# A change to a kernel

A Trainium2 kernel in raw Bass. Each change is traced through the code before it is run; then its result is given, and at the end why.

## The inputs

From the reference program:

~~~python
kernel_name = 'mk_sandwich_d1_jaxref_r8_36f747'
~~~

The reference program's inputs, by name, type and shape:

~~~text
L0_attn_x: float32 [16, 256, 128]
L0_attn_Wqkv: float32 [384, 128]
L0_attn_bqkv: float32 [384]
L0_attn_Wout: float32 [128, 128]
L0_attn_bout: float32 [128]
L0_attn_Wimp: float32 [1, 128]
L0_attn_bimp: float32 [1]
L0_attn_Walpha: float32 [16, 128]
L0_attn_balpha: float32 [16]
L0_attn_spike_threshold: float32 []
L0_attn_log_k: float32 [16]
L0_attn_qk_scale: float32 []
L0_ffn_Wr: float32 [8, 128]
L0_ffn_W1: float32 [8, 128, 512]
L0_ffn_b1: float32 [8, 512]
L0_ffn_Wo: float32 [512, 128]
L0_ffn_bo: float32 [128]
L0_ffn_gamma: float32 [128]
L0_ffn_beta: float32 [128]
~~~

## The kernel

This version passes the check below. Parts that the changes do not touch are left out, as marked.

~~~python
from contextlib import ExitStack
from math import factorial
import concourse.bass as bass
from concourse import mybir
ALU = mybir.AluOpType
ACT = mybir.ActivationFunctionType
F32 = mybir.dt.float32
F16 = mybir.dt.float16
BF16 = mybir.dt.bfloat16
AX = mybir.AxisListType.X
ds = bass.ds
P = 128
LN_EPS = 1e-5
FFN_EPS = 1e-12
M_MIN = 1.00000095367431640625
HS = 16.0
MASKED = -1e30
def sandwich(nc, x, w_all, b_all, wout, bout, thr, log_k, qk_scale, wr, w1, b1, wo, bo, gamma, beta, out):
    N, C = x.shape
    H = log_k.shape[1]
    D = C // H
    NE, _, FI = w1.shape
    NP_ = w_all.shape[1]
    NT = N // P
    TB = 2
    NB = NT // TB
    FC = FI // P
    QI, KI, VI, II, AI = 0, C, 2 * C, 3 * C, 3 * C + 1
    G4 = 4
    NG = NT // G4
    CH = 1024
    CHUNKS = [(0, (0, 1), (0, 1, 2, 3)), (0, (2, 3), (0, 1, 2, 3)), (1, (0, 1), (0, 1)),
              (1, (2, 3), (0, 1)), (1, (0, 1), (2, 3)), (1, (2, 3), (2, 3))]
    NC_ = len(CHUNKS)
    HALVES = 2 * NC_
    YW = H // 2 * (D + 1)
    def heads_of(c):
        tt, rows, quads = CHUNKS[c]
        width = P * (tt + 1)
        got = []
        for bank, r in enumerate(rows):
            for n, g in enumerate(quads):
                got.append((4 * g + r, bank * 512 + n * width, width))
        return got
    ctx = ExitStack()
    with ctx:
        def sb(name, shape, dt=F32):
            return ctx.enter_context(nc.sbuf_tensor(name, shape, dt))
        def ps(name, shape, dt=F32):
            return ctx.enter_context(nc.psum_tensor(name, shape, dt))
        def sem(name):
            return ctx.enter_context(nc.semaphore(name))
        xin = sb("xin", [P, NT, C])
        yatt = xin
        big = sb("big", [P, NT * NP_])
# ... lines 56 to 73 left out
        ident = sb("ident", [P, P])
# ... lines 75 to 79 left out
        st6 = sb("st6", [P, NT, 6])
        mu = sb("mu", [P, NT])
        var = sb("var", [P, NT])
        tmp = sb("tmp", [P, 2, NT])
        nmr = sb("nmr", [P, NT])
        zaf = za[:, :, :, :].rearrange("p a c n -> p (a c n)")
        zbf = zb[:, :, :].rearrange("p c n -> p (c n)")
# ... lines 87 to 101 left out
        w1s = big[:, 0:NE * FI].rearrange("p (e f) -> p e f", e=NE)
# ... lines 103 to 106 left out
        o += C
        wrs = big[:, o:o + NE]
        o += NE
        b1s = big[0:NE, o:o + FI]
        o += FI
        bouts, bos, gams, bets = (big[:, o + n * C:o + (n + 1) * C] for n in range(4))
        o += 4 * C
        xte = big[:, o:o + 2 * G4 * P].rearrange("p (u n) -> p u n", u=2)
        o += 2 * G4 * P
        gel = big[:, o:o + FC * G4 * P].rearrange("p (k n) -> p k n", k=FC)
        o += FC * G4 * P
        oht = big[0:NE, o:o + 2 * G4 * P].rearrange("e (u n) -> e u n", u=2)
        o += 2 * G4 * P
        assert o <= NT * NP_
        GC = G4 * C
        x1 = zaf[:, 0:NT * C].rearrange("p (t n) -> p t n", n=C)
        br = zaf[:, NT * C:2 * NT * C].rearrange("p (t n) -> p t n", n=C)
# ... lines 124 to 127 left out
        hts = ytr
        lg = zbf[:, 4 * GC:4 * GC + G4 * NE].rearrange("p (t e) -> p t e", e=NE)
        lgm = zbf[:, 4 * GC + 64:4 * GC + 64 + G4]
        eqr = zbf[:, 4 * GC + 128:4 * GC + 128 + G4 * NE].rearrange("p (t e) -> p t e", e=NE)
        eqm = zbf[:, 4 * GC + 192:4 * GC + 192 + G4]
        oh = zbf[:, 5 * GC:5 * GC + 2 * G4 * NE].rearrange("p (u t e) -> p u t e", u=2, t=G4)
        ohb = zbf[:, 5 * GC + 64:5 * GC + 64 + G4 * NE].bitcast(BF16).rearrange("p (u t e) -> p u t e", u=2, t=G4)
        rank = zbf[:, 4 * GC + 256:4 * GC + 256 + NE]
        score = [ps(f"score{n}", [P, CH]) for n in range(2)]
        tra = [ps(f"tra{n}", [P, 512]) for n in range(2)]
        bld = ps("bld", [P, 8 * P], F16)
        yps = ps("yps", [P, 512])
        bldf = bld[:, :].bitcast(F32)
# ... lines 141 to 179 left out
        wc_in = sem("wc_in")
# ... lines 181 to 191 left out
        oh_ok = sem("oh_ok")
        oh_tr = sem("oh_tr")
        oht_ok = sem("oht_ok")
        mk_ps = sem("mk_ps")
        xe_ok = sem("xe_ok")
        xe_used = sem("xe_used")
        pre_ps = sem("pre_ps")
        gel_ok = sem("gel_ok")
        dn_ps = sem("dn_ps")
        yf_ok = sem("yf_ok")
        fin_ok = sem("fin_ok")
        out_ok = sem("out_ok")
        c_cp = sem("c_cp")
        hs_ok = sem("hs_ok")
        hln_ok = sem("hln_ok")
        tm_ps = sem("tm_ps")
        stat_c = sem("stat_c")
        root_c = sem("root_c")
        rstd_c = sem("rstd_c")
        nrm_ok = sem("nrm_ok")
        bn_ok = sem("bn_ok")
        dve_b = sem("dve_b")
        x1_ok = sem("x1_ok")
        oh_step = sem("oh_step")
        yr_ok = sem("yr_ok")
        gb_ok = sem("gb_ok")
        block = ctx.enter_context(nc.Block())
        seen = sem("seen")
        CONSTS = 10
        EUC, HYP = 0, 1
        @block.sync
        def _(sp):
            xv = x.rearrange("(t p) n -> p t n", p=P)
            sp.dma_start(xin[:, :, :], xv).then_inc(x_in, 16)
            sp.dma_start(wall[:, :], w_all).then_inc(wa_in, 16)
            sp.dma_start(ball[:, :], b_all.broadcast_to([P, NP_])).then_inc(wa_in, 16)
            sp.dma_start(lk[:, :], log_k.broadcast_to([P, H])).then_inc(cn_in, 16)
            sp.dma_start(sc1[:, 0:1], thr.broadcast_to([P, 1])).then_inc(cn_in, 16)
            sp.dma_start(sc1[:, 1:2], qk_scale.broadcast_to([P, 1])).then_inc(cn_in, 16)
            sp.wait_ge(v_ok, 2 * NB)
            sp.dma_start(wouts, wout).then_inc(wc_in, 16)
            sp.dma_start(bouts, bout.broadcast_to([P, C])).then_inc(wc_in, 16)
            sp.dma_start(wrs, wr).then_inc(wc_in, 16)
            sp.dma_start(w1s, w1.rearrange("e p f -> p e f")).then_inc(wc_in, 16)
            sp.dma_start(wos, wo.rearrange("(k p) n -> p k n", p=P)).then_inc(wc_in, 16)
            sp.dma_start(b1s, b1).then_inc(wc_in, 16)
            sp.dma_start(bos, bo.broadcast_to([P, C])).then_inc(wc_in, 16)
            sp.dma_start(gams, gamma.broadcast_to([P, C])).then_inc(wc_in, 16)
            sp.dma_start(bets, beta.broadcast_to([P, C])).then_inc(wc_in, 16)
            sp.wait_ge(t_ps, NB * HALVES)
            sp.dma_start(x1, xv).then_inc(xc_in, 16)
            ov = out.rearrange("(t p) n -> p t n", p=P)
            with sp.Fori(0, NG) as n:
                sp.wait_ge(fin_ok, n + 1)
                sp.dma_start(ov[:, ds(n * G4, G4), :], x1[:, ds(n * G4, G4), :]).then_inc(out_ok, 16)
            sp.wait_ge(out_ok, 16 * NG)
        def reuse(eng, signal, count):
            if not (isinstance(count, int) and count <= 0):
                eng.wait_ge(signal, count)
        def groups(eng, group):
            group(0, 0)
            group(1, 1)
            with eng.Fori(1, NG // 2) as i:
                group(i * 2, 0)
                group(i * 2 + 1, 1)
        def expert_groups(eng, group):
            group(0, 0)
            group(1, 1)
            with eng.Fori(1, NG // 2 - 1) as i:
                group(i * 2, 0)
                group(i * 2 + 1, 1)
            group(NG - 2, 0)
            group(NG - 1, 1, last=True)
        def items(prev, work):
            if prev and work:
                return [("floor", 0), ("floor", 1), ("mix", 0), ("floor", 2), ("floor", 3), ("mix", 1), ("floor", 4),
                        ("floor", 5), ("mix", 2), ("mix", 3), ("mix", 4), ("mix", 5)]
            return [("floor" if work else "mix", c) for c in range(NC_)]
        def steps(eng, step):
            step(0, 0, has_prev=False, has_two=False)
            step(1, 1, has_two=False)
            step(2, 0)
            with eng.Fori(0, (NB - 4) // 2) as i:
                step(i * 2 + 3, 1)
                step(i * 2 + 4, 0)
            step(NB - 1, 1, build=False)
            step(NB, 0, work=False, build=False)
        @block.gpsimd
        def _(pool):
# ... lines 281 to 295 left out
            TS = 13
# ... lines 297 to 301 left out
                def per_head(a):
                    return a.unsqueeze(3).broadcast_to([P, TB, H, D])
# ... lines 304 to 337 left out
            def factors(b, par, first):
                if not first:
                    pool.wait_ge(x_ok, (b - 1) * NC_)
                nc.gpsimd.tensor_copy(acb[:, par, :].rearrange("p (t h) -> p t h", h=H),
                                      acf[:, ds(b * TB, TB), :]).then_inc(v_ok, 1)
            def values(b, par, first):
                if not first:
                    pool.wait_ge(pv_ok, (b - 1) * HALVES)
                for t in range(TB):
                    last = nc.gpsimd.tensor_copy(
                        vone[:, par, t, :, 0:D],
                        proj[:, ds(b * TB + t, 1), VI:VI + C].rearrange("p a (h d) -> p (a h) d", d=D))
                last.then_inc(v_ok, 1)
            def subtract(b, par, c):
                tt = CHUNKS[c][0]
                pool.wait_ge(sc_ok, b * NC_ + c + 1)
                pool.sem_inc(seen)
                for h, col, width in heads_of(c):
                    v = za[:, par, c, col:col + width]
                    last = nc.gpsimd.tensor_scalar(v, v, -1.0, mxs[:, par, tt * H + h:tt * H + h + 1],
                                                   ALU.mult, ALU.add)
                last.then_inc(sub_ok, 1)
            def step(s, par, has_prev=True, has_two=True, work=True, build=True):
                if work:
                    factors(s, par, not has_prev)
                if build:
                    tokens(s + 1)
                for c in range(NC_):
                    if has_prev:
                        subtract(s - 1, 1 - par, c)
                    if work and c == 3:
                        values(s, par, not has_prev)
            tokens(0)
            steps(pool, step)
            def group1(n, u):
                pool.wait_ge(y_ok, NB)
                reuse(pool, c_tr, n)
                nc.gpsimd.tensor_copy(ycp[:, u, :].rearrange("p (t n) -> p t n", n=C),
                                      yatt[:, ds(n * G4, G4), :]).then_inc(c_cp, 1)
            groups(pool, group1)
            def group2(n, u):
                pool.wait_ge(hs_ok, n + 1)
                nc.gpsimd.tensor_copy(hln[:, ds(n * G4, G4), :],
                                      hs[:, u, :].rearrange("p (t n) -> p t n", n=C)).then_inc(hln_ok, 1)
            groups(pool, group2)
        @block.tensor
        def _(pe):
            pe.wait_ge(const_ok, CONSTS)
            pe.wait_ge(wa_in, 32)
            def group3(n, u):
                pe.wait_ge(xn_ok, n + 1)
                reuse(pe, xnt_ok, n)
                for k in range(G4):
                    last = nc.tensor.transpose(tra[u][:, k * P:(k + 1) * P], xn[:, u, k, :], ident[:, :])
                last.then_inc(xnt_ps, 1)
                pe.wait_ge(xnt_ok, n + 1)
                for k in range(G4):
                    reuse(pe, proj_ok, n * G4)
                    nc.tensor.matmul(score[k // 2][:, (k % 2) * 512:(k % 2) * 512 + NP_],
                                     xnt[:, u, k * P:(k + 1) * P], wall[:, :],
                                     start=True, stop=True).then_inc(proj_ps, 1)
            groups(pe, group3)
            def fill(b, kind, side, idx):
                pe.wait_ge(tok_ok, b + 1)
                pe.wait_ge(opd_ok, idx)
                for g in range(4):
                    for t in range(TB):
                        src = stk[:, t, 2 * side + kind, 4 * g:4 * g + 4, :, :].rearrange("p h s d -> p (h s d)")
                        last = nc.tensor.transpose(bld[:, (g * TB + t) * P:(g * TB + t + 1) * P], src, ident16[:, :])
                last.then_inc(fill_ok, 1)
# ... lines 408 to 444 left out
            def turn(b, par, c):
                pe.wait_ge(sub_ok, b * NC_ + c + 1)
                for j in range(2):
                    k = 2 * c + j
                    reuse(pe, exp_ok, b * HALVES + k - 1)
                    for n in range(4):
                        last = nc.tensor.transpose(tra[j][:, n * P:(n + 1) * P],
                                                   za[:, par, c, j * 512 + n * P:j * 512 + (n + 1) * P], ident[:, :])
                    last.then_inc(t_ps, 1)
# ... lines 454 to 474 left out
            def untangle(b, idx):
                pe.wait_ge(yev_ok, b + 1)
                pe.wait_ge(opd_ok, idx)
                for tt in range(TB):
                    for half in range(2):
                        last = nc.tensor.transpose(bldf[:, (tt * 2 + half) * YW:(tt * 2 + half + 1) * YW],
                                                   ysb[:, (half * TB + tt) * P:(half * TB + tt + 1) * P],
                                                   ident[0:YW, 0:YW])
                last.then_inc(ytr_ps, 1)
# ... lines 484 to 486 left out
                def prod(pos):
                    produce(s, par, work, has_prev, pos)
# ... lines 489 to 558 left out
            pe.wait_ge(y_ok, NB - 1)
            untangle(NB - 1, 4 * NB)
            pe.wait_ge(sc_ok, NB * NC_)
            pe.wait_ge(wc_in, 16 * 9)
            def group4(n, u):
                pe.wait_ge(c_cp, n + 1)
                reuse(pe, c_ev, n)
                for k in range(G4):
                    last = nc.tensor.transpose(tra[u][:, k * P:(k + 1) * P], ycp[:, u, k * P:(k + 1) * P], ident[:, :])
                last.then_inc(c_tr, 1)
                pe.wait_ge(c_ev, n + 1)
                reuse(pe, ao_ok, n)
                for k in range(G4):
                    last = nc.tensor.matmul(score[u][:, k * P:(k + 1) * P], ytr[:, u, k * P:(k + 1) * P], wouts,
                                            start=True, stop=True)
                last.then_inc(c_pj, 1)
            groups(pe, group4)
            pre_bank = [score[0][:, 0:512], score[0][:, 512:1024], score[1][:, 0:512], score[1][:, 512:1024]]
            def route(n, u):
                pe.wait_ge(hs_ok, n + 1)
                reuse(pe, oht_ok, n)
                for k in range(G4):
                    last = nc.tensor.transpose(bldf[:, k * P:(k + 1) * P], hs[:, u, k * P:(k + 1) * P], ident[:, :])
                last.then_inc(h_tr, 1)
                pe.wait_ge(h_ev, n + 1)
                for k in range(G4):
                    last = nc.tensor.matmul(bldf[:, k * NE:(k + 1) * NE], hts[:, u, k * P:(k + 1) * P], wrs,
                                            start=True, stop=True)
                last.then_inc(lg_ps, 1)
                pe.wait_ge(oh_ok, n + 1)
                for k in range(G4):
                    last = nc.tensor.transpose(bldf[0:NE, k * P:(k + 1) * P], oh[:, u, k, :], ident[:, :])
                last.then_inc(oh_tr, 1)
            def spread(n, u, e):
                if e < 2:
                    reuse(pe, xe_ok, n * NE)
                else:
                    pe.wait_ge(xe_ok, n * NE + e - 1)
                for k in range(G4):
                    last = nc.tensor.matmul(tra[e % 2][:, k * P:(k + 1) * P],
                                            ohb[:, u, k, e:e + 1].broadcast_to([P, P]), identb[:, :],
                                            start=True, stop=True)
                last.then_inc(mk_ps, 1)
            def up(n, u):
                pe.wait_ge(oht_ok, n + 1)
                spread(n, u, 0)
                spread(n, u, 1)
                for f in range(FC):
                    reuse(pe, gel_ok, n * FC)
                    nc.tensor.matmul(pre_bank[f], b1s[:, f * P:(f + 1) * P], oht[:, u, :], start=True, stop=False)
                for e in range(NE):
                    pe.wait_ge(xe_ok, n * NE + e + 1)
                    for f in range(FC):
                        last = nc.tensor.matmul(pre_bank[f], w1s[:, e, f * P:(f + 1) * P], xte[:, e % 2, :],
                                                start=False, stop=(e == NE - 1))
                        if e == NE - 1:
                            last.then_inc(pre_ps, 1)
                    if e < NE - 1:
# ... lines 617 to 619 left out
            def down(n):
                pe.wait_ge(gel_ok, (n + 1) * FC)
                reuse(pe, yf_ok, n)
                for k in range(G4):
                    for f in range(FC):
                        last = nc.tensor.matmul(yps[:, k * P:(k + 1) * P], gel[:, f, k * P:(k + 1) * P], wos[:, f, :],
                                                start=(f == 0), stop=(f == FC - 1))
                last.then_inc(dn_ps, 1)
            def expert_group(n, u, last=False):
                up(n, u)
                if not last:
                    route(n + 1, 1 - u)
                down(n)
            route(0, 0)
            expert_groups(pe, expert_group)
        @block.scalar
        def _(act):
            act.wait_ge(dve_a, 1)
            nc.scalar.activation(curv[:, 1, :], curv[:, 0, :], ACT.Exp).then_inc(act_a, 1)
            nc.scalar.activation(sc1[:, 2:3], sc1[:, 1:2], ACT.Exp, scale=-1.0).then_inc(act_a, 1)
            act.wait_ge(act_a, 1)
            nc.scalar.activation(curv[:, 2, :], curv[:, 1, :], ACT.Ln, bias=1.0).then_inc(act_a, 1)
            act.wait_ge(stat_ok, 1)
            nc.scalar.activation(nmr[:, :], var[:, :], ACT.Sqrt).then_inc(root_ok, 1)
            def group5(n, u):
                act.wait_ge(rstd_ok, 1)
                reuse(act, xnt_ps, n)
                for k in range(G4):
                    last = nc.scalar.activation(
                        xn[:, u, k, :], xin[:, ds(n * G4 + k, 1), :].rearrange("p a n -> p (a n)"), ACT.Identity,
                        scale=var[:, ds(n * G4 + k, 1)], bias=nmr[:, ds(n * G4 + k, 1)])
                last.then_inc(xn_ok, 1)
# ... lines 652 to 662 left out
            def evac(par, kind, side, idx):
                act.wait_ge(fill_ok, idx + 1)
                nc.scalar.activation(opd[:, par, 2 * side + kind, :, :].rearrange("p g n -> p (g n)"), bld[:, :],
                                     ACT.Copy).then_inc(opd_ok, 1)
            def log(s, par, c):
                act.wait_ge(z_ok, s * NC_ + c + 1)
                nc.scalar.activation(za[:, par, c, :], za[:, par, c, :], ACT.Ln).then_inc(l_ok, 1)
            def exps(b, c):
                for j in range(2):
                    k = 2 * c + j
                    act.wait_ge(t_ps, b * HALVES + k + 1)
                    reuse(act, pv_ok, b * HALVES + k - 3)
                    nc.scalar.activation(pt[:, k % 4, :], tra[j][:, :], ACT.Exp, scale=-1.0).then_inc(exp_ok, 1)
            def feature_y(b):
                act.wait_ge(pv_ok, (b + 1) * HALVES)
                reuse(act, ytr_ps, b)
                nc.scalar.activation(ysb[:, :], yps[0:YW, :], ACT.Copy).then_inc(yev_ok, 1)
# ... lines 680 to 716 left out
            def group6(n, u):
                act.wait_ge(c_tr, n + 1)
                reuse(act, c_pj, n)
                nc.scalar.activation(ytr[:, u, :], tra[u][:, :], ACT.Copy).then_inc(c_ev, 1)
            groups(act, group6)
            def scaled(dst, src, t):
                return nc.scalar.activation(dst, src.rearrange("p a n -> p (a n)"), ACT.Identity,
                                            scale=var[:, ds(t, 1)], bias=nmr[:, ds(t, 1)])
            def root(stage):
                act.wait_ge(stat_c, stage + 1)
                nc.scalar.activation(nmr[:, :], var[:, :], ACT.Sqrt).then_inc(root_c, 1)
                act.wait_ge(rstd_c, stage + 1)
            def in_place(stage):
                with act.Fori(0, NG) as n:
                    for k in range(G4):
                        t = n * G4 + k
                        last = scaled(br[:, ds(t, 1), :].rearrange("p a n -> p (a n)"), br[:, ds(t, 1), :], t)
                    last.then_inc(nrm_ok, 1)
            root(0)
            in_place(0)
            root(1)
            def feed(n, u):
                for k in range(G4):
                    t = n * G4 + k
                    last = scaled(hs[:, u, k * P:(k + 1) * P], x1[:, ds(t, 1), :], t)
                last.then_inc(hs_ok, 1)
            def route(n, u):
                act.wait_ge(oh_tr, n + 1)
                nc.scalar.activation(oht[:, u, :], bldf[0:NE, :], ACT.Copy).then_inc(oht_ok, 1)
            def gelu(n):
                reuse(act, dn_ps, n)
                for f in range(FC):
                    act.wait_ge(pre_ps, n * FC + f + 1)
                    nc.scalar.activation(gel[:, f, :], [score[0][:, 0:512], score[0][:, 512:1024], score[1][:, 0:512],
                                                        score[1][:, 512:1024]][f], ACT.Gelu).then_inc(gel_ok, 1)
            def expert_group(n, u, last=False, feeds=True):
                if feeds:
                    act.wait_ge(h_tr, n + 1)
                    act.wait_ge(hln_ok, n + 1)
                    feed(n + 2, u)
                gelu(n)
                if not last:
                    route(n + 1, 1 - u)
            feed(0, 0)
            feed(1, 1)
            route(0, 0)
            expert_group(0, 0)
            expert_group(1, 1)
            with act.Fori(1, NG // 2 - 1) as i:
                expert_group(i * 2, 0)
                expert_group(i * 2 + 1, 1)
            expert_group(NG - 2, 0, feeds=False)
            expert_group(NG - 1, 1, last=True, feeds=False)
            root(2)
            in_place(2)
            root(3)
            in_place(3)
        @block.vector
        def _(dve):
            V = nc.vector
            count_a = [0]
            def link(ins):
                count_a[0] += 1
                ins.then_inc(dve_a, 1)
                dve.wait_ge(dve_a, count_a[0])
            count_c = [0]
            def link_c(ins):
                count_c[0] += 1
                ins.then_inc(dve_c, 1)
                dve.wait_ge(dve_c, count_c[0])
            def moments(eps, chain):
                chain(V.tensor_tensor(mu[:, :], st6[:, :, 1], st6[:, :, 4], ALU.add))
                chain(V.tensor_tensor(tmp[:, 0, :], st6[:, :, 1], st6[:, :, 4], ALU.subtract))
                chain(V.tensor_tensor(tmp[:, 1, :], st6[:, :, 2], st6[:, :, 5], ALU.add))
                chain(V.tensor_scalar(mu[:, :], mu[:, :], 0.5, None, ALU.mult))
                chain(V.scalar_tensor_tensor(tmp[:, 0, :], tmp[:, 0, :], 0.25, tmp[:, 0, :], ALU.mult, ALU.mult))
                chain(V.scalar_tensor_tensor(tmp[:, 0, :], tmp[:, 1, :], 1.0 / C, tmp[:, 0, :], ALU.mult, ALU.add))
                return V.tensor_scalar(var[:, :], tmp[:, 0, :], eps, None, ALU.add)
            def inverses(chain):
                chain(V.reciprocal(var[:, :], nmr[:, :]))
                return V.scalar_tensor_tensor(nmr[:, :], mu[:, :], -1.0, var[:, :], ALU.mult, ALU.mult)
            dve.wait_ge(cn_in, 48)
            link(V.scalar_tensor_tensor(curv[:, 0, :], lk[:, :], -1.0, lk[:, :], ALU.mult, ALU.min))
            dve.wait_ge(act_a, 3)
# ... lines 801 to 809 left out
            with dve.Fori(0, NG) as n:
                for k in range(G4):
                    last = V.bn_stats(st6[:, ds(n * G4 + k, 1), :], xin[:, ds(n * G4 + k, 1), :])
                last.then_inc(bn_ok, 1)
            dve.wait_ge(bn_ok, NG)
            def link_b(ins):
                count_b[0] += 1
                ins.then_inc(dve_b, 1)
                dve.wait_ge(dve_b, count_b[0])
# ... lines 819 to 829 left out
            def group7(n, u):
                dve.wait_ge(xnt_ps, n + 1)
                reuse(dve, proj_ps, n * G4)
                V.tensor_copy(xnt[:, u, :], tra[u][:, :]).then_inc(xnt_ok, 1)
                for k in range(G4):
                    dve.wait_ge(proj_ps, n * G4 + k + 1)
                    V.tensor_tensor(proj[:, ds(n * G4 + k, 1), :].rearrange("p a n -> p (a n)"),
                                    score[k // 2][:, (k % 2) * 512:(k % 2) * 512 + NP_], ball[:, :],
                                    ALU.add).then_inc(proj_ok, 1)
# ... lines 839 to 871 left out
            def floor(s, c, bank2, has_prev):
                dve.wait_ge(m_ps, s * NC_ + c + 1)
                if has_prev:
                    dve.wait_ge(z_ok, (s - 1) * NC_ + c + 1)
                V.tensor_scalar(zb[:, c, :], bank2[:, :], -M_MIN * HS * HS, 0.0, ALU.add,
                                ALU.max).then_inc(w_ok, 1)
            def normalise(b):
                dve.wait_ge(ytr_ps, b + 1)
                V.reciprocal(rin[:, :], yv[:, :, D]).then_inc(yn_step, 1)
                dve.wait_ge(yn_step, b * 2 + 1)
                rv = rin[:, :].rearrange("p (t h) -> p t h", h=H)
                V.tensor_tensor(rv, rv, spk[:, ds(b * TB, TB)].unsqueeze(2).broadcast_to([P, TB, H]),
                                ALU.mult).then_inc(yn_step, 1)
                dve.wait_ge(yn_step, b * 2 + 2)
                V.tensor_tensor(yatt[:, ds(b * TB, TB), :].rearrange("p t (h d) -> p (t h) d", d=D), yv[:, :, 0:D],
                                rin[:, :].unsqueeze(2).broadcast_to([P, TB * H, D]), ALU.mult).then_inc(y_ok, 1)
# ... lines 888 to 904 left out
            def add_roots(s, par, c):
                dve.wait_ge(s_ok, s * NC_ + c + 1)
                V.tensor_tensor(za[:, par, c, :], za[:, par, c, :], zb[:, c, :], ALU.add).then_inc(z_ok, 1)
            def step(s, par, has_prev=True, has_two=True, work=True, build=True):
                sums = {8: (0,), 9: (1, 2), 10: (3, 4), 11: (5,)} if has_prev and work else {}
                for pos, (kind, c) in enumerate(items(has_prev, work)):
# ... lines 911 to 920 left out
                        add_roots(s, par, n)
            steps(dve, step)
            normalise(NB - 1)
            dve.wait_ge(wc_in, 16 * 9)
            def group8(n, u):
                dve.wait_ge(c_pj, n + 1)
                V.tensor_tensor(br[:, ds(n * G4, G4), :], score[u][:, 0:512].rearrange("p (t n) -> p t n", n=C),
                                bouts.unsqueeze(1).broadcast_to([P, G4, C]), ALU.add).then_inc(ao_ok, 1)
                dve.wait_ge(ao_ok, n + 1)
                for k in range(G4):
                    last = V.bn_stats(st6[:, ds(n * G4 + k, 1), :], br[:, ds(n * G4 + k, 1), :])
                last.then_inc(bn_ok, 1)
            groups(dve, group8)
            dve.wait_ge(bn_ok, 2 * NG)
            moments(LN_EPS, link_c).then_inc(stat_c, 1)
            dve.wait_ge(root_c, 1)
            inverses(link_c).then_inc(rstd_c, 1)
            dve.wait_ge(xc_in, 16)
            with dve.Fori(0, NG) as n:
                dve.wait_ge(nrm_ok, n + 1)
                V.tensor_tensor(x1[:, ds(n * G4, G4), :], x1[:, ds(n * G4, G4), :], br[:, ds(n * G4, G4), :],
                                ALU.add).then_inc(x1_ok, 1)
                dve.wait_ge(x1_ok, n + 1)
                for k in range(G4):
# ... lines 945 to 950 left out
            link_c(last)
            dve.wait_ge(root_c, 2)
            inverses(link_c).then_inc(rstd_c, 1)
            OS = 6
            def route(n, u):
                dve.wait_ge(h_tr, n + 1)
                V.tensor_copy(hts[:, u, :], bldf[:, :]).then_inc(h_ev, 1)
                dve.wait_ge(lg_ps, n + 1)
                V.tensor_copy(lg, bldf[:, 0:G4 * NE].rearrange("p (t e) -> p t e", e=NE)).then_inc(oh_step, 1)
                dve.wait_ge(oh_step, n * OS + 1)
                V.tensor_reduce(lgm, lg, AX, ALU.max).then_inc(oh_step, 1)
                dve.wait_ge(oh_step, n * OS + 2)
                V.tensor_tensor(lg, lg, lgm.unsqueeze(2).broadcast_to([P, G4, NE]), ALU.is_equal).then_inc(oh_step, 1)
                dve.wait_ge(oh_step, n * OS + 3)
                V.tensor_tensor(eqr, lg, rank.unsqueeze(1).broadcast_to([P, G4, NE]), ALU.mult).then_inc(oh_step, 1)
                dve.wait_ge(oh_step, n * OS + 4)
                V.tensor_reduce(eqm, eqr, AX, ALU.max).then_inc(oh_step, 1)
                dve.wait_ge(oh_step, n * OS + 5)
                V.tensor_tensor(ohb[:, u, :, :], eqr, eqm.unsqueeze(2).broadcast_to([P, G4, NE]),
                                ALU.is_equal).then_inc(oh_step, 1)
                V.tensor_tensor(oh[:, u, :, :], eqr, eqm.unsqueeze(2).broadcast_to([P, G4, NE]),
                                ALU.is_equal).then_inc(oh_ok, 1)
            def select(n, u):
                for e in range(NE):
                    dve.wait_ge(mk_ps, n * NE + e + 1)
                    if e < 2:
                        reuse(dve, pre_ps, n * FC)
                    else:
                        dve.wait_ge(xe_used, n * (NE - 1) + e - 1)
                    V.tensor_tensor(xte[:, e % 2, :], hts[:, u, :], tra[e % 2][:, :], ALU.mult).then_inc(xe_ok, 1)
            def finish(n):
                dve.wait_ge(dn_ps, n + 1)
                g = br[:, ds(n * G4, G4), :]
                V.tensor_tensor(g, yps[:, :].rearrange("p (t n) -> p t n", n=C),
                                bos.unsqueeze(1).broadcast_to([P, G4, C]), ALU.add).then_inc(yf_ok, 1)
                dve.wait_ge(yf_ok, n + 1)
                dve.wait_ge(hln_ok, n + 1)
                V.tensor_tensor(g, g, hln[:, ds(n * G4, G4), :], ALU.add).then_inc(yr_ok, 1)
                dve.wait_ge(yr_ok, n + 1)
                for k in range(G4):
                    last = V.bn_stats(st6[:, ds(n * G4 + k, 1), :], br[:, ds(n * G4 + k, 1), :])
                last.then_inc(bn_ok, 1)
            def expert_group(n, u, last=False):
                select(n, u)
                if not last:
                    route(n + 1, 1 - u)
                finish(n)
            route(0, 0)
            expert_groups(dve, expert_group)
            dve.wait_ge(bn_ok, 4 * NG)
            moments(FFN_EPS, link_c).then_inc(stat_c, 1)
            dve.wait_ge(root_c, 3)
            inverses(link_c).then_inc(rstd_c, 1)
            with dve.Fori(0, NG) as n:
                g = br[:, ds(n * G4, G4), :]
                dve.wait_ge(nrm_ok, n + NG + 1)
                V.tensor_tensor(g, g, gams.unsqueeze(1).broadcast_to([P, G4, C]), ALU.mult).then_inc(gb_ok, 1)
                dve.wait_ge(gb_ok, n * 2 + 1)
                V.tensor_tensor(g, g, bets.unsqueeze(1).broadcast_to([P, G4, C]), ALU.add).then_inc(gb_ok, 1)
                dve.wait_ge(gb_ok, n * 2 + 2)
                for k in range(G4):
                    last = V.bn_stats(st6[:, ds(n * G4 + k, 1), :], br[:, ds(n * G4 + k, 1), :])
                last.then_inc(bn_ok, 1)
            dve.wait_ge(bn_ok, 5 * NG)
            moments(LN_EPS, link_c).then_inc(stat_c, 1)
            dve.wait_ge(root_c, 4)
            inverses(link_c).then_inc(rstd_c, 1)
            with dve.Fori(0, NG) as n:
                dve.wait_ge(nrm_ok, n + 2 * NG + 1)
                V.tensor_tensor(x1[:, ds(n * G4, G4), :], x1[:, ds(n * G4, G4), :], br[:, ds(n * G4, G4), :],
                                ALU.add).then_inc(fin_ok, 1)
def kernel(**inputs):
    import numpy as np
    import concourse.bacc as bacc
    from concourse import mybir as _mybir
    from concourse.bass_utils import run_bass_kernel_spmd
    a = {k.replace("L0_", ""): np.asarray(v) for k, v in inputs.items()}
    shape = a["attn_x"].shape
    c = shape[-1]
    data = {
        "x": a["attn_x"].reshape(-1, c),
        "w_all": np.concatenate([a["attn_Wqkv"], a["attn_Wimp"], a["attn_Walpha"]], 0).T,
        "b_all": np.concatenate([a["attn_bqkv"], a["attn_bimp"], a["attn_balpha"]], 0).reshape(1, -1),
        "wout": a["attn_Wout"].T,
        "bout": a["attn_bout"].reshape(1, -1),
        "thr": a["attn_spike_threshold"].reshape(1, 1),
        "log_k": a["attn_log_k"].reshape(1, -1),
        "qk_scale": a["attn_qk_scale"].reshape(1, 1),
        "wr": a["ffn_Wr"].T,
        "w1": a["ffn_W1"],
        "b1": a["ffn_b1"],
        "wo": a["ffn_Wo"],
        "bo": a["ffn_bo"].reshape(1, -1),
        "gamma": a["ffn_gamma"].reshape(1, -1),
        "beta": a["ffn_beta"].reshape(1, -1),
    }
    nc = bacc.Bacc("TRN2", target_bir_lowering=False, num_devices=1)
    arrays, args = {}, []
    for name, v in data.items():
        v = np.ascontiguousarray(v)
        arrays["in_" + name] = v
        args.append(nc.dram_tensor("in_" + name, v.shape, _mybir.dt.from_np(v.dtype), kind="ExternalInput").ap())
    out = nc.dram_tensor("out_x", data["x"].shape, _mybir.dt.float32, kind="ExternalOutput").ap()
    sandwich(nc, *args, out)
    r = run_bass_kernel_spmd(nc, [arrays], core_ids=[0])
    return r.results[0]["out_x"].reshape(shape)
~~~

## The check

Each version is built for the chip and then run in the instruction-level simulator with its race detector on. The run must end, and the outputs must be finite and agree with the reference within bounds. A version can fail by a data race, a semaphore race, a deadlock, NaN or inf, wrong values, a read of memory that it has not written, or a refusal by the build. The simulator fills memory that was never written with NaN and refuses most reads of bytes that still belong to an earlier tile.

## Change 1, to the kernel above

~~~diff
--- before.py
+++ after.py
@@ -14,6 +14,7 @@
 FFN_EPS = 1e-12
 M_MIN = 1.00000095367431640625
 HS = 16.0
+WS = 64.0
 MASKED = -1e30
 def sandwich(nc, x, w_all, b_all, wout, bout, thr, log_k, qk_scale, wr, w1, b1, wo, bo, gamma, beta, out):
     N, C = x.shape
@@ -107,16 +108,28 @@
         o += C
         wrs = big[:, o:o + NE]
         o += NE
-        b1s = big[0:NE, o:o + FI]
+        LO = 32
+        b1s = big[0:LO + NE, o:o + FI]
         o += FI
         bouts, bos, gams, bets = (big[:, o + n * C:o + (n + 1) * C] for n in range(4))
         o += 4 * C
-        xte = big[:, o:o + 2 * G4 * P].rearrange("p (u n) -> p u n", u=2)
-        o += 2 * G4 * P
-        gel = big[:, o:o + FC * G4 * P].rearrange("p (k n) -> p k n", k=FC)
-        o += FC * G4 * P
-        oht = big[0:NE, o:o + 2 * G4 * P].rearrange("e (u n) -> e u n", u=2)
-        o += 2 * G4 * P
+        GT = G4 * P
+        xte = big[:, o:o + 2 * GT].bitcast(F16).rearrange("p (u s n) -> p u s n", u=2, s=2)
+        o += 2 * GT
+        gel = big[:, o:o + FC * GT].rearrange("p (k n) -> p k n", k=FC)
+        o += FC * GT
+        oht = big[0:LO + NE, o:o + GT].bitcast(F16).rearrange("e (u n) -> e u n", u=2)
+        o += GT
+        w1h = big[:, o:o + NE * FI // 2].bitcast(F16).rearrange("p (e f) -> p e f", e=NE)
+        o += NE * FI // 2
+        b16 = big[0:LO + NE, o:o + FI // 2].bitcast(F16)
+        o += FI // 2
+        ht16 = big[:, o:o + 2 * GT].bitcast(F16).rearrange("p (u s n) -> p u s n", u=2, s=2)
+        o += 2 * GT
+        gst = big[:, o:o + G4 * 6].rearrange("p (t n) -> p t n", n=6)
+        o += G4 * 6
+        gmu, gvar, gnmr, gt0, gt1 = (big[:, o + n * G4:o + (n + 1) * G4] for n in range(5))
+        o += 5 * G4
         assert o <= NT * NP_
         GC = G4 * C
         x1 = zaf[:, 0:NT * C].rearrange("p (t n) -> p t n", n=C)
@@ -130,8 +143,13 @@
         lgm = zbf[:, 4 * GC + 64:4 * GC + 64 + G4]
         eqr = zbf[:, 4 * GC + 128:4 * GC + 128 + G4 * NE].rearrange("p (t e) -> p t e", e=NE)
         eqm = zbf[:, 4 * GC + 192:4 * GC + 192 + G4]
-        oh = zbf[:, 5 * GC:5 * GC + 2 * G4 * NE].rearrange("p (u t e) -> p u t e", u=2, t=G4)
-        ohb = zbf[:, 5 * GC + 64:5 * GC + 64 + G4 * NE].bitcast(BF16).rearrange("p (u t e) -> p u t e", u=2, t=G4)
+        OW = LO + NE
+        oh = zbf[:, 5 * GC:5 * GC + 2 * G4 * OW].rearrange("p (u t e) -> p u t e", u=2, t=G4)
+        o = 5 * GC + 2 * G4 * OW
+        ohb = zbf[:, o:o + G4 * NE].bitcast(BF16).rearrange("p (u t e) -> p u t e", u=2, t=G4)
+        o += G4 * NE
+        w1l = zbf[:, o:o + NE * FI // 2].bitcast(F16).rearrange("p (e f) -> p e f", e=NE)
+        assert o + NE * FI // 2 <= NC_ * CH
         rank = zbf[:, 4 * GC + 256:4 * GC + 256 + NE]
         score = [ps(f"score{n}", [P, CH]) for n in range(2)]
         tra = [ps(f"tra{n}", [P, 512]) for n in range(2)]
@@ -214,7 +232,15 @@
         x1_ok = sem("x1_ok")
         oh_step = sem("oh_step")
         yr_ok = sem("yr_ok")
-        gb_ok = sem("gb_ok")
+        w16_step = sem("w16_step")
+        w16_ok = sem("w16_ok")
+        h16_ok = sem("h16_ok")
+        oh_zero = sem("oh_zero")
+        ln_step = sem("ln_step")
+        stat_g = sem("stat_g")
+        root_g = sem("root_g")
+        rstd_g = sem("rstd_g")
+        nrm_g = sem("nrm_g")
         block = ctx.enter_context(nc.Block())
         seen = sem("seen")
         CONSTS = 10
@@ -234,7 +260,8 @@
             sp.dma_start(wrs, wr).then_inc(wc_in, 16)
             sp.dma_start(w1s, w1.rearrange("e p f -> p e f")).then_inc(wc_in, 16)
             sp.dma_start(wos, wo.rearrange("(k p) n -> p k n", p=P)).then_inc(wc_in, 16)
-            sp.dma_start(b1s, b1).then_inc(wc_in, 16)
+            sp.dma_start(b1s[0:NE, :], b1).then_inc(wc_in, 16)
+            sp.dma_start(b1s[LO:LO + NE, :], b1).then_inc(wc_in, 16)
             sp.dma_start(bos, bo.broadcast_to([P, C])).then_inc(wc_in, 16)
             sp.dma_start(gams, gamma.broadcast_to([P, C])).then_inc(wc_in, 16)
             sp.dma_start(bets, beta.broadcast_to([P, C])).then_inc(wc_in, 16)
@@ -375,6 +402,20 @@
                 nc.gpsimd.tensor_copy(ycp[:, u, :].rearrange("p (t n) -> p t n", n=C),
                                       yatt[:, ds(n * G4, G4), :]).then_inc(c_cp, 1)
             groups(pool, group1)
+            def scaled_halves(w, high, low, k0):
+                nc.gpsimd.tensor_scalar(w, w, WS, 0.0, ALU.mult, ALU.add).then_inc(w16_step, 1)
+                pool.wait_ge(w16_step, k0 + 1)
+                nc.gpsimd.tensor_scalar(high, w, 1.0, 0.0, ALU.mult, ALU.add).then_inc(w16_step, 1)
+                pool.wait_ge(w16_step, k0 + 2)
+                return nc.gpsimd.tensor_tensor(low, w, high, ALU.subtract)
+            pool.wait_ge(wc_in, 16 * 10)
+            scaled_halves(w1s, w1h, w1l, 0).then_inc(w16_ok, 1)
+            nc.gpsimd.memset(b16, 0.0).then_inc(w16_step, 1)
+            pool.wait_ge(w16_step, 3)
+            b_low = b16[LO:LO + NE, :]
+            nc.gpsimd.tensor_scalar(b16[0:NE, :], b1s[0:NE, :], WS, 0.0, ALU.mult, ALU.add).then_inc(w16_ok, 1)
+            scaled_halves(b1s[LO:LO + NE, :], b_low, b_low, 3).then_inc(w16_ok, 1)
+            pool.wait_ge(w16_ok, 3)
             def group2(n, u):
                 pool.wait_ge(hs_ok, n + 1)
                 nc.gpsimd.tensor_copy(hln[:, ds(n * G4, G4), :],
@@ -559,7 +600,7 @@
             pe.wait_ge(y_ok, NB - 1)
             untangle(NB - 1, 4 * NB)
             pe.wait_ge(sc_ok, NB * NC_)
-            pe.wait_ge(wc_in, 16 * 9)
+            pe.wait_ge(wc_in, 16 * 10)
             def group4(n, u):
                 pe.wait_ge(c_cp, n + 1)
                 reuse(pe, c_ev, n)
@@ -586,8 +627,9 @@
                                             start=True, stop=True)
                 last.then_inc(lg_ps, 1)
                 pe.wait_ge(oh_ok, n + 1)
-                for k in range(G4):
-                    last = nc.tensor.transpose(bldf[0:NE, k * P:(k + 1) * P], oh[:, u, k, :], ident[:, :])
+                pe.sem_inc(seen)
+                for k in range(G4):
+                    last = nc.tensor.transpose(bldf[0:OW, k * P:(k + 1) * P], oh[:, u, k, :], ident[:, :])
                 last.then_inc(oh_tr, 1)
             def spread(n, u, e):
                 if e < 2:
@@ -605,12 +647,13 @@
                 spread(n, u, 1)
                 for f in range(FC):
                     reuse(pe, gel_ok, n * FC)
-                    nc.tensor.matmul(pre_bank[f], b1s[:, f * P:(f + 1) * P], oht[:, u, :], start=True, stop=False)
+                    nc.tensor.matmul(pre_bank[f], b16[:, f * P:(f + 1) * P], oht[:, u, :], start=True, stop=False)
                 for e in range(NE):
                     pe.wait_ge(xe_ok, n * NE + e + 1)
                     for f in range(FC):
-                        last = nc.tensor.matmul(pre_bank[f], w1s[:, e, f * P:(f + 1) * P], xte[:, e % 2, :],
-                                                start=False, stop=(e == NE - 1))
+                        for w, half in ((w1h, 0), (w1h, 1), (w1l, 0)):
+                            last = nc.tensor.matmul(pre_bank[f], w[:, e, f * P:(f + 1) * P], xte[:, e % 2, half, :],
+                                                    start=False, stop=(e == NE - 1 and w is w1l))
                         if e == NE - 1:
                             last.then_inc(pre_ps, 1)
                     if e < NE - 1:
@@ -631,6 +674,7 @@
                     route(n + 1, 1 - u)
                 down(n)
             route(0, 0)
+            pe.wait_ge(w16_ok, 3)
             expert_groups(pe, expert_group)
         @block.scalar
         def _(act):
@@ -742,35 +786,45 @@
                 last.then_inc(hs_ok, 1)
             def route(n, u):
                 act.wait_ge(oh_tr, n + 1)
-                nc.scalar.activation(oht[:, u, :], bldf[0:NE, :], ACT.Copy).then_inc(oht_ok, 1)
+                nc.scalar.activation(oht[:, u, :], bldf[0:OW, :], ACT.Copy).then_inc(oht_ok, 1)
             def gelu(n):
                 reuse(act, dn_ps, n)
                 for f in range(FC):
                     act.wait_ge(pre_ps, n * FC + f + 1)
                     nc.scalar.activation(gel[:, f, :], [score[0][:, 0:512], score[0][:, 512:1024], score[1][:, 0:512],
-                                                        score[1][:, 512:1024]][f], ACT.Gelu).then_inc(gel_ok, 1)
-            def expert_group(n, u, last=False, feeds=True):
+                                                        score[1][:, 512:1024]][f], ACT.Gelu,
+                                         scale=1.0 / WS).then_inc(gel_ok, 1)
+            def polish(n):
+                for half in range(2):
+                    act.wait_ge(stat_g, n * 2 + half + 1)
+                    nc.scalar.activation(gnmr, gvar, ACT.Sqrt).then_inc(root_g, 1)
+                    act.wait_ge(rstd_g, n * 2 + half + 1)
+                    act.sem_inc(seen)
+                    for k in range(G4):
+                        v = br[:, ds(n * G4 + k, 1), :].rearrange("p a n -> p (a n)")
+                        last = nc.scalar.activation(v, v, ACT.Identity, scale=gvar[:, k:k + 1], bias=gnmr[:, k:k + 1])
+                    last.then_inc(nrm_g, 1)
+            def expert_group(n, u, last=False, feeds=True, first=False):
                 if feeds:
                     act.wait_ge(h_tr, n + 1)
                     act.wait_ge(hln_ok, n + 1)
                     feed(n + 2, u)
+                if not first:
+                    polish(n - 1)
                 gelu(n)
                 if not last:
                     route(n + 1, 1 - u)
             feed(0, 0)
             feed(1, 1)
             route(0, 0)
-            expert_group(0, 0)
+            expert_group(0, 0, first=True)
             expert_group(1, 1)
             with act.Fori(1, NG // 2 - 1) as i:
                 expert_group(i * 2, 0)
                 expert_group(i * 2 + 1, 1)
             expert_group(NG - 2, 0, feeds=False)
             expert_group(NG - 1, 1, last=True, feeds=False)
-            root(2)
-            in_place(2)
-            root(3)
-            in_place(3)
+            polish(NG - 1)
         @block.vector
         def _(dve):
             V = nc.vector
@@ -784,17 +838,19 @@
                 count_c[0] += 1
                 ins.then_inc(dve_c, 1)
                 dve.wait_ge(dve_c, count_c[0])
-            def moments(eps, chain):
-                chain(V.tensor_tensor(mu[:, :], st6[:, :, 1], st6[:, :, 4], ALU.add))
-                chain(V.tensor_tensor(tmp[:, 0, :], st6[:, :, 1], st6[:, :, 4], ALU.subtract))
-                chain(V.tensor_tensor(tmp[:, 1, :], st6[:, :, 2], st6[:, :, 5], ALU.add))
-                chain(V.tensor_scalar(mu[:, :], mu[:, :], 0.5, None, ALU.mult))
-                chain(V.scalar_tensor_tensor(tmp[:, 0, :], tmp[:, 0, :], 0.25, tmp[:, 0, :], ALU.mult, ALU.mult))
-                chain(V.scalar_tensor_tensor(tmp[:, 0, :], tmp[:, 1, :], 1.0 / C, tmp[:, 0, :], ALU.mult, ALU.add))
-                return V.tensor_scalar(var[:, :], tmp[:, 0, :], eps, None, ALU.add)
-            def inverses(chain):
-                chain(V.reciprocal(var[:, :], nmr[:, :]))
-                return V.scalar_tensor_tensor(nmr[:, :], mu[:, :], -1.0, var[:, :], ALU.mult, ALU.mult)
+            def moments(eps, chain, stats=(st6, mu, var, tmp[:, 0, :], tmp[:, 1, :])):
+                st, m, v, t0, t1 = stats
+                chain(V.tensor_tensor(m[:, :], st[:, :, 1], st[:, :, 4], ALU.add))
+                chain(V.tensor_tensor(t0, st[:, :, 1], st[:, :, 4], ALU.subtract))
+                chain(V.tensor_tensor(t1, st[:, :, 2], st[:, :, 5], ALU.add))
+                chain(V.tensor_scalar(m[:, :], m[:, :], 0.5, None, ALU.mult))
+                chain(V.scalar_tensor_tensor(t0, t0, 0.25, t0, ALU.mult, ALU.mult))
+                chain(V.scalar_tensor_tensor(t0, t1, 1.0 / C, t0, ALU.mult, ALU.add))
+                return V.tensor_scalar(v[:, :], t0, eps, None, ALU.add)
+            def inverses(chain, stats=(mu, var, nmr)):
+                m, v, r = stats
+                chain(V.reciprocal(v[:, :], r[:, :]))
+                return V.scalar_tensor_tensor(r[:, :], m[:, :], -1.0, v[:, :], ALU.mult, ALU.mult)
             dve.wait_ge(cn_in, 48)
             link(V.scalar_tensor_tensor(curv[:, 0, :], lk[:, :], -1.0, lk[:, :], ALU.mult, ALU.min))
             dve.wait_ge(act_a, 3)
@@ -921,7 +977,9 @@
                         add_roots(s, par, n)
             steps(dve, step)
             normalise(NB - 1)
-            dve.wait_ge(wc_in, 16 * 9)
+            V.memset(oh, 0.0).then_inc(oh_zero, 1)
+            dve.wait_ge(oh_zero, 1)
+            dve.wait_ge(wc_in, 16 * 10)
             def group8(n, u):
                 dve.wait_ge(c_pj, n + 1)
                 V.tensor_tensor(br[:, ds(n * G4, G4), :], score[u][:, 0:512].rearrange("p (t n) -> p t n", n=C),
@@ -965,19 +1023,27 @@
                 V.tensor_tensor(eqr, lg, rank.unsqueeze(1).broadcast_to([P, G4, NE]), ALU.mult).then_inc(oh_step, 1)
                 dve.wait_ge(oh_step, n * OS + 4)
                 V.tensor_reduce(eqm, eqr, AX, ALU.max).then_inc(oh_step, 1)
+                V.tensor_copy(ht16[:, u, 0, :], hts[:, u, :]).then_inc(h16_ok, 1)
+                dve.wait_ge(h16_ok, n * 2 + 1)
+                V.tensor_tensor(ht16[:, u, 1, :], hts[:, u, :], ht16[:, u, 0, :], ALU.subtract).then_inc(h16_ok, 1)
                 dve.wait_ge(oh_step, n * OS + 5)
                 V.tensor_tensor(ohb[:, u, :, :], eqr, eqm.unsqueeze(2).broadcast_to([P, G4, NE]),
                                 ALU.is_equal).then_inc(oh_step, 1)
-                V.tensor_tensor(oh[:, u, :, :], eqr, eqm.unsqueeze(2).broadcast_to([P, G4, NE]),
-                                ALU.is_equal).then_inc(oh_ok, 1)
-            def select(n, u):
-                for e in range(NE):
+                for first in (0, LO):
+                    last = V.tensor_tensor(oh[:, u, :, first:first + NE], eqr,
+                                           eqm.unsqueeze(2).broadcast_to([P, G4, NE]), ALU.is_equal)
+                last.then_inc(oh_ok, 1)
+            def select(n, u, experts):
+                dve.wait_ge(h16_ok, (n + 1) * 2)
+                for e in experts:
                     dve.wait_ge(mk_ps, n * NE + e + 1)
                     if e < 2:
                         reuse(dve, pre_ps, n * FC)
                     else:
                         dve.wait_ge(xe_used, n * (NE - 1) + e - 1)
-                    V.tensor_tensor(xte[:, e % 2, :], hts[:, u, :], tra[e % 2][:, :], ALU.mult).then_inc(xe_ok, 1)
+                    V.tensor_tensor(xte[:, e % 2, :, :], ht16[:, u, :, :],
+                                    tra[e % 2][:, :].unsqueeze(1).broadcast_to([P, 2, GT]),
+                                    ALU.mult).then_inc(xe_ok, 1)
             def finish(n):
                 dve.wait_ge(dn_ps, n + 1)
                 g = br[:, ds(n * G4, G4), :]
@@ -987,38 +1053,63 @@
                 dve.wait_ge(hln_ok, n + 1)
                 V.tensor_tensor(g, g, hln[:, ds(n * G4, G4), :], ALU.add).then_inc(yr_ok, 1)
                 dve.wait_ge(yr_ok, n + 1)
-                for k in range(G4):
-                    last = V.bn_stats(st6[:, ds(n * G4 + k, 1), :], br[:, ds(n * G4 + k, 1), :])
+                stats(n)
+            def stats(n):
+                dve.sem_inc(seen)
+                for k in range(G4):
+                    last = V.bn_stats(gst[:, k:k + 1, :], br[:, ds(n * G4 + k, 1), :])
                 last.then_inc(bn_ok, 1)
-            def expert_group(n, u, last=False):
-                select(n, u)
+            LS = 16
+            def linked(base):
+                count = [base]
+                def chain(ins):
+                    count[0] = count[0] + 1
+                    ins.then_inc(ln_step, 1)
+                    dve.wait_ge(ln_step, count[0])
+                return chain
+            gstats = (gst, gmu, gvar, gt0, gt1)
+            ginv = (gmu, gvar, gnmr)
+            def polish(n, part):
+                g = br[:, ds(n * G4, G4), :]
+                base = n * LS
+                if part == 0:
+                    dve.wait_ge(bn_ok, 3 * NG + n * 2 + 1)
+                    moments(FFN_EPS, linked(base), gstats).then_inc(stat_g, 1)
+                elif part == 1:
+                    dve.wait_ge(root_g, n * 2 + 1)
+                    inverses(linked(base + 6), ginv).then_inc(rstd_g, 1)
+                elif part == 2:
+                    chain = linked(base + 7)
+                    dve.wait_ge(nrm_g, n * 2 + 1)
+                    chain(V.tensor_tensor(g, g, gams.unsqueeze(1).broadcast_to([P, G4, C]), ALU.mult))
+                    chain(V.tensor_tensor(g, g, bets.unsqueeze(1).broadcast_to([P, G4, C]), ALU.add))
+                    stats(n)
+                    dve.wait_ge(bn_ok, 3 * NG + n * 2 + 2)
+                    moments(LN_EPS, chain, gstats).then_inc(stat_g, 1)
+                elif part == 3:
+                    dve.wait_ge(root_g, n * 2 + 2)
+                    inverses(linked(base + 15), ginv).then_inc(rstd_g, 1)
+                else:
+                    dve.wait_ge(nrm_g, n * 2 + 2)
+                    V.tensor_tensor(x1[:, ds(n * G4, G4), :], x1[:, ds(n * G4, G4), :], g, ALU.add).then_inc(fin_ok, 1)
+            def expert_group(n, u, last=False, first=False):
+                for part, experts in enumerate(((0, 1, 2), (3, 4), (5,), (6,), (7,))):
+                    select(n, u, experts)
+                    if not first:
+                        polish(n - 1, part)
                 if not last:
                     route(n + 1, 1 - u)
                 finish(n)
             route(0, 0)
-            expert_groups(dve, expert_group)
-            dve.wait_ge(bn_ok, 4 * NG)
-            moments(FFN_EPS, link_c).then_inc(stat_c, 1)
-            dve.wait_ge(root_c, 3)
-            inverses(link_c).then_inc(rstd_c, 1)
-            with dve.Fori(0, NG) as n:
-                g = br[:, ds(n * G4, G4), :]
-                dve.wait_ge(nrm_ok, n + NG + 1)
-                V.tensor_tensor(g, g, gams.unsqueeze(1).broadcast_to([P, G4, C]), ALU.mult).then_inc(gb_ok, 1)
-                dve.wait_ge(gb_ok, n * 2 + 1)
-                V.tensor_tensor(g, g, bets.unsqueeze(1).broadcast_to([P, G4, C]), ALU.add).then_inc(gb_ok, 1)
-                dve.wait_ge(gb_ok, n * 2 + 2)
-                for k in range(G4):
-                    last = V.bn_stats(st6[:, ds(n * G4 + k, 1), :], br[:, ds(n * G4 + k, 1), :])
-                last.then_inc(bn_ok, 1)
-            dve.wait_ge(bn_ok, 5 * NG)
-            moments(LN_EPS, link_c).then_inc(stat_c, 1)
-            dve.wait_ge(root_c, 4)
-            inverses(link_c).then_inc(rstd_c, 1)
-            with dve.Fori(0, NG) as n:
-                dve.wait_ge(nrm_ok, n + 2 * NG + 1)
-                V.tensor_tensor(x1[:, ds(n * G4, G4), :], x1[:, ds(n * G4, G4), :], br[:, ds(n * G4, G4), :],
-                                ALU.add).then_inc(fin_ok, 1)
+            expert_group(0, 0, first=True)
+            expert_group(1, 1)
+            with dve.Fori(1, NG // 2 - 1) as i:
+                expert_group(i * 2, 0)
+                expert_group(i * 2 + 1, 1)
+            expert_group(NG - 2, 0)
+            expert_group(NG - 1, 1, last=True)
+            for part in range(5):
+                polish(NG - 1, part)
 def kernel(**inputs):
     import numpy as np
     import concourse.bacc as bacc
~~~

### Trace

1. Hunks in order.
 - `WS = 64.0` is new.
 - `big` layout: `b1s` grows to 40 partitions, `xte`, `oht` become F16, and `w1h`, `b16`, `ht16`, `gst`, `gmu..gt1` are new.
 - `zbf` layout: `oh` widens to OW=40, `ohb` moves, `w1l` is new.
 - Semaphores: `gb_ok` goes, nine are added.
 - SP: `b1` is loaded twice, so `wc_in` has ten DMAs.
 - Pool: splits weights and bias into halves between group1 and group2.
 - PE: 40-wide transposes, `b16` bias, three matmuls per expert and f, a wait on `w16_ok`.
 - ACT: 40-row `oht`, Gelu with `scale=1.0 / WS`, `polish`.
 - DVE: parametrised `moments` and `inverses`, `oh` memset, `ht16`, split `select`, `polish` in five parts, tail loops removed.

2. Space. Heads are `4*g+r` with g, r below 4, so H=16; four pre-banks point to FC=4, FI=512. ycp is 4 tiles of C in a 512 bank, so C=128; NP_=3·128+1+16=401. With NE=8 the weights and vectors reach 4096+512+128+8+512+512=5768 floats, if the left-out offsets hold only `w1s`, `wos`, `wouts`. The old total is 5768+1024+2048+1024=9864, which needs NT≥25; NT is a multiple of 8, so at least 32, giving 12832. New total: 5768+1024+2048+512+2048+256+1024+24+20=12724, which fits by 108 floats (432 bytes). In `zbf`: oh 2560..2880, ohb 2880..2912, w1l 2912..4960, under 6144. The shapes agree after bitcast: `ht16` 1024 floats = 2·2·512 halves, `oht` 512 = 2·512, `w1l` 2048 = 8·512.

3. Does an old user still own those bytes? `zb` is attention scratch. DVE issues the `oh` memset after `normalise(NB - 1)`, which waits `ytr_ps`; that chain passes through yev, pv, exp, t_ps, sub, and back to the sums that follow `add_roots`. Pool writes `w1l` after group1's `wait_ge(y_ok, NB)`. `big` is `proj`; SP waits `v_ok` 2·NB before loading, and the Pool's `wc_in` 160 follows it. `rank` lies at 2304..2312, outside. Where `hs` and `hln` lie is left out (lines 124 to 127), so an overlap of `w1l` with them cannot be settled from print; `lg` at 4·GC suggests two pairs fill 0..2048.

4. Pool split. `scaled_halves(w1s, w1h, w1l, 0)`: step 1 scales, waits 1; step 2 casts, waits 2; then the subtraction raises `w16_ok`. The memset makes step 3, waited. `b16[0:NE]` is written, then `scaled_halves(..., 3)` makes 4 and 5, waited as `k0 + 1` and `k0 + 2`. The second subtraction reads and writes `b_low` elementwise, on one pattern. `w16_ok` ends at 3, which PE awaits. Rows 8..31 of `b1s` are never loaded; is anything reading them? Only `b1s[0:NE]` and `b1s[LO:LO + NE]` are read, and `b16` rows 8..31 are memset to zero. No PSUM operand reaches GpSimd, as the Trainium skill on GPSIMD requires.

5. `wc_in`: wouts, bouts, wrs, w1s, wos, b1, b1, bos, gams, bets = 10, and PE, DVE and Pool all wait 160.

6. One-hot. `oh` is zeroed and `oh_zero` awaited; each route writes columns 0..7 and 32..39, with `oh_ok` on the later write. PE transposes [128,40] into `bldf[0:40]`, ACT copies 40 rows to F16. The bias matmul has K=40, so it gives high plus low bias, times 64; the experts add hi·hi, lo·hi and hi·lo, times 64, and Gelu divides. `start=True` is on the bias matmul only, one bank per f, so the groups do not clear one another (PSUM page of the Trainium skill). The dropped low·low term is tiny. `stop` falls on the `w1l` matmul and `last` is that one, so `pre_ps` counts 4 per group. The `xe_used` lines are left out, but they follow `last`.

7. `ht16`. Route n raises `h16_ok` to 2n+1, waits, then to 2n+2; `select` waits (n+1)·2. `hts` is ready: `lg_ps` follows PE's wait on `h_ev`. The DVE operands are SBUF F16 and one PSUM tensor, output SBUF F16; at most one PSUM input, all starting at partition 0. Slot u is rewritten two groups later, after `h_tr` chained through `up`. `oh_step` still gets six increments per route.

8. `polish` counts. `bn_ok`: NG, 2·NG, then presumably 3·NG from the left-out lines, as the old 4·NG after the experts implies. finish(0) gives 3NG+1, polish(0) part 2 gives +2, finish(1) +3; the waits are 3NG+2n+1 and +2: they match for n=0, 1 and NG-1 (5NG-1, 5NG). `ln_step`: six, one, two, six, one = 16 = LS, with bases +0, +6, +7, +15. For a middle trip n=5 these are 80, 86, 87, 95, ending 96.

9. Is there a wait cycle? At group n, ACT needs `h_tr` n+1 and `hln_ok` n+1, both from group n-1's PE route and feed, then `stat_g`, given by DVE part 0 after select 0..2. Those need `mk_ps` and `xe_used`, from PE, whose `up(n)` needs `gel_ok` n·FC, already given by gelu(n-1). ACT then waits `rstd_g`; DVE gives it in part 1 after `root_g`, part 3 likewise. `gelu(n)` follows, then `dn_ps` and `finish(n)`. PE's `route(n + 1)` needs `hs_ok` n+2, fed at n-1, and `oht_ok` n+1, from ACT's previous trip. The first group skips polish on both engines; the last is drained on both. No cycle.

10. Shared statistics. `gvar` is read by Sqrt, then rewritten by reciprocal after `root_g`; read as scale, then rewritten by part 2 after `nrm_g`. `gnmr` is rewritten by Sqrt only after a `stat_g` that itself follows `nrm_g`. `gst` is rewritten by finish(n) after polish(n-1) has ended its chained moments. The same-engine read-after-write hazard that the vector page warns of is covered: every chained step waits `ln_step`, and part 0 and part 2 wait `bn_ok`. `feed` keeps `var` and `nmr`, which polish no longer overwrites. The removed `root(2)`, `root(3)` and `in_place` calls go with the removed `root_c` 3, 4 and `nrm_ok` waits; `gb_ok` has no user left.

11. Output. Part 4 adds into x1[n-1] and raises `fin_ok` once per group, NG in all; feed read that x1 chunk two groups earlier, ordered through `hs_ok` and `h_tr`. `seen` has increments but no printed wait, so it can order nothing wrongly.

12. Weighing. No printed line yields a fault. The riskiest new access is the interleaved `gvar`/`gnmr` sharing, closed by `dve.wait_ge(nrm_g, n * 2 + 1)`; the remaining doubt is where the left-out `hs` lies relative to `w1l`. The forecast is a pass.

Verdict before the run: it passes the check (chance of passing: 77 in 100).

### Result

The version passed the check.

## Why change 1 passed

A near version failed with a data race:

~~~text
RaceCondition: Serialization hazard (Pool instruction with Q7 core 0 reading SBUF partitions 32-47 then Pool instruction with Q7 core 2 reading SBUF partitions 32-47): the earlier instruction is Pool instruction #815 and engine Pool is only synchronized with Pool instructions through #814 when the current instruction issues; two Q7 cores both reading, or both writing, the same 16 SBUF partitions at the same time can corrupt data and hang the Pool engine (seen on trn2 hardware). Make the Pool engine wait for the earlier instruction's completion before it issues the current one.
Earlier instruction:
[cut]
~~~

From that version to this one:

~~~diff
--- before.py
+++ after.py
@@ -416,4 +416,5 @@
             nc.gpsimd.tensor_scalar(b16[0:NE, :], b1s[0:NE, :], WS, 0.0, ALU.mult, ALU.add).then_inc(w16_ok, 1)
             scaled_halves(b1s[LO:LO + NE, :], b_low, b_low, 3).then_inc(w16_ok, 1)
+            pool.wait_ge(w16_ok, 3)
             def group2(n, u):
                 pool.wait_ge(hs_ok, n + 1)
~~~

The fragile place is the Pool's bias split. `scaled_halves(b1s[LO:LO + NE, :], b_low, b_low, 3)` works on operands starting at partition 32, and a Pool instruction's Q7 cores are counted from the operand's start partition, so core 0 serves partitions 32 to 39 there. The next compute instruction is the `tensor_copy` of `group2`, on 128 partitions from start 0, where core 2 serves 32 to 47.

The line between them is `pool.wait_ge(w16_ok, 3)`. The third `w16_ok` increment sits on the split's last instruction, the `tensor_tensor` subtraction. Without it only `pool.wait_ge(hs_ok, n + 1)` stands there, which waits on ScalarE.

The near version lacks just that line. Its message has core 0, then core 2, reading partitions 32-47, with Pool synchronized only through #814. Likely #815 is that subtraction and #814 the cast, which `pool.wait_ge(w16_step, k0 + 2)` covers at value 5.

The rule comes from the message; the GPSIMD page of the Trainium skill agrees that Pool instructions in sequence are no barrier between cores. In the earlier kernel `group1` and `group2` both start at partition 0, so each core keeps its own partitions. The chip was not run.

The trace in hindsight. The forecast was right. No step examined the deciding line: step 4 recounts `w16_step` correctly but says "`w16_ok` ends at 3, which PE awaits" and never treats the Pool's own wait or the partition-32 start.

Step 9 is false in "`hln_ok` n+1, both from group n-1's PE route and feed": the Pool's `group2(n)` raises it, after the feed of group n-2.

Step 11 is false in "two groups earlier": part 4 on `x1[n-1]` runs in group n, while `feed` read it in group n-3, three earlier.

Steps 3, 6 and 8 rested partly on left-out lines. The pass settles step 3's doubt over `hs` and `w1l` for this check.

To carry over. When a change adds Pool compute on operands that start at another partition than their neighbours', check that a wait or an explicit drain puts the earlier instruction's completion before the next one in which a different core also reads, or also writes, the same 16 partitions.
